# A change to a kernel

A Trainium2 kernel in Tile. Each change is traced through the code before it is run; then its result is given, and at the end why.

## The inputs

From the reference program:

~~~python
kernel_name = 'mk_sandwich_d2_jaxref_r8_893c63'
~~~

The reference program's inputs, by name, type and shape:

~~~text
L0_attn_x: float32 [4, 512, 256]
L0_attn_A_log: float32 [256, 16]
L0_attn_D: float32 [256]
L0_attn_W_xproj: float32 [96, 256]
L0_attn_W_dt: float32 [256, 64]
L0_attn_b_dt: float32 [256]
L0_ffn_gamma: float32 [256]
L0_ffn_beta: float32 [256]
L0_ffn_weight: float32 [256, 256]
L0_ffn_bias: float32 [256]
L0_ffn_alpha: float32 [256]
L1_attn_W_delta: float32 [256, 128]
L1_attn_W_dt: float32 [128, 256]
L1_attn_b_dt: float32 [256]
L1_attn_W_B: float32 [256, 16]
L1_attn_W_C: float32 [256, 16]
L1_attn_A_log: float32 [256, 16]
L1_attn_D: float32 [256]
L1_ffn_gate_w: float32 [16, 256]
L1_ffn_w1: float32 [16, 176, 256]
L1_ffn_w2: float32 [16, 256, 176]
L1_ffn_w3: float32 [16, 176, 256]
L1_ffn_sw1: float32 [352, 256]
L1_ffn_sw2: float32 [256, 352]
L1_ffn_sw3: float32 [352, 256]
~~~

## The kernel

This version passes the check below.

~~~python
from contextlib import ExitStack
import numpy as np
import concourse.bacc as bacc
import concourse.bass as bass
import concourse.tile as tile
from concourse import mybir
from concourse._compat import with_exitstack
from concourse.bass_utils import run_bass_kernel_spmd
from concourse.masks import make_identity
F32 = mybir.dt.float32
BF16 = mybir.dt.bfloat16
I32 = mybir.dt.int32
U32 = mybir.dt.uint32
AF = mybir.ActivationFunctionType
ALU = mybir.AluOpType
AX = mybir.AxisListType
PSUM = bass.MemoryType.PSUM
DRAM = bass.MemoryType.DRAM
P = 128
NB = 4
L = 512
D = 256
NS = 16
TB = L // P
T = NB * L
NE = 16
NI = 176
CI = 88
SI = 352
EPS = 1e-5
ACT_SET_EXP_LN = 6
GROUPS = ((0, 1), (2, 3))
BB_ENG = ("act", "dve", "act", "dve")
P_DVE = (5, 11)
H_BUFS = 3
BB_BUFS = 2
ORDER = ((0, 0), (0, 1), (0, 2), (1, 0), (1, 1), (0, 3), (1, 2), (1, 3))
MID = 1
DIRECT = (((2, 5, 8, 11, 14),) * NB, ((2, 5, 8, 11, 14),) * NB)
P_BUFS = 2
@with_exitstack
def tile_block(
    ctx: ExitStack,
    tc: tile.TileContext,
    x,
    a_A_log,
    a_D,
    a_W_xproj,
    a_W_dt,
    a_b_dt,
    f_gamma,
    f_beta,
    f_weight,
    f_bias,
    f_alpha,
    c_W_delta,
    c_W_dt,
    c_b_dt,
    c_W_B,
    c_W_C,
    c_A_log,
    c_D,
    m_gate,
    m_w1,
    m_w2,
    m_w3,
    m_sw1,
    m_sw2,
    m_sw3,
    out,
):
    nc = tc.nc
    nc.scalar.add_instruction(
        mybir.InstLoadActFuncSet(
            name=nc.get_next_instruction_name(),
            engine=mybir.EngineType.Activation,
            act_func_set_id=ACT_SET_EXP_LN,
        )
    )
    xf = x.flatten_outer_dims()
    of = out.flatten_outer_dims()
    const = ctx.enter_context(tc.tile_pool(name="const", bufs=1))
    work = ctx.enter_context(tc.tile_pool(name="work", bufs=2))
    small = ctx.enter_context(tc.tile_pool(name="small", bufs=4))
    ps = ctx.enter_context(tc.tile_pool(name="ps", bufs=2, space=PSUM))
    psb = ctx.enter_context(tc.tile_pool(name="psb", bufs=2, space=PSUM))
    psy = ctx.enter_context(tc.tile_pool(name="psy", bufs=1, space=PSUM))
    dram = ctx.enter_context(tc.tile_pool(name="dram", bufs=1, space=DRAM))
    def pmo(name):
        return ps.tile([P, 512], F32, tag="mo", name=name)
    def pmm(name):
        return ps.tile([P, 512], F32, tag="mm", name=name)
    xres = const.tile([P, NB * TB, D], F32, tag="xres", name="xres")
    def load_x(b):
        nc.sync.dma_start(
            xres[:, b * TB : (b + 1) * TB, :],
            xf[b * L : (b + 1) * L, :].rearrange("(k p) d -> p k d", p=P),
        )
    load_x(0)
    ident = const.tile([P, P], F32, tag="ident", name="ident")
    make_identity(nc, ident)
    identb = const.tile([P, P], BF16, tag="identb", name="identb")
    nc.vector.tensor_copy(identb, ident)
    zer = const.tile([1, 512], BF16, tag="zer", name="zer")
    nc.gpsimd.memset(zer, 0.0)
    epst = const.tile([P, 1], F32, tag="epst", name="epst")
    nc.gpsimd.memset(epst, EPS)
    def load_cols(src, name, eng):
        t = const.tile([P, 2], F32, tag=name, name=name)
        eng.dma_start(t, src.rearrange("(h p) -> p h", p=P))
        return t
    def load_A(src, name, eng):
        t = const.tile([P, 2, NS], F32, tag=name, name=name)
        eng.dma_start(t, src.rearrange("(h p) n -> p h n", p=P))
        nc.scalar.activation(t, t, AF.Exp)
        nc.vector.tensor_scalar_mul(t, t, -1.0)
        return t
    def stage(shape, name, tag):
        if tag == "wexp":
            return work.tile(shape, F32, tag="xm", name=name, bufs=2)
        if tag == "wexp2":
            return work.tile(shape, F32, tag="w2n", name=name, bufs=1)
        return work.tile(shape, F32, tag="z", name=name, bufs=2)
    wx_n = stage([96, D], "wx_n", "wsmall")
    nc.sync.dma_start(wx_n, a_W_xproj)
    wdt_n = stage([P, 2, 64], "wdt_n", "wsmall")
    nc.sync.dma_start(wdt_n, a_W_dt.rearrange("(h p) r -> p h r", p=P))
    bdt0 = load_cols(a_b_dt, "bdt0", nc.sync)
    A0 = load_A(a_A_log, "A0", nc.sync)
    D0 = load_cols(a_D, "D0", nc.sync)
    wxT = const.tile([P, 2, 96], F32, tag="wxT", name="wxT")
    pt = pmm("pt_wx")
    for c in range(2):
        nc.tensor.transpose(
            pt[:, c * 96 : (c + 1) * 96], wx_n[:, c * P : (c + 1) * P], ident[:96, :96]
        )
    nc.vector.tensor_copy(wxT, pt[:, :192].rearrange("p (c e) -> p c e", c=2))
    wdtT0 = const.tile([64, D], F32, tag="wdtT0", name="wdtT0")
    pt = pmm("pt_wdt")
    for h in range(2):
        nc.tensor.transpose(pt[:64, h * P : (h + 1) * P], wdt_n[:, h, :], ident)
    nc.vector.tensor_copy(wdtT0, pt[:64, :D])
    wdel = const.tile([P, 2, P], F32, tag="wdel", name="wdel")
    wbc = const.tile([P, 2, 2 * NS], F32, tag="wbc", name="wbc")
    wdt1 = const.tile([P, D], F32, tag="wdt1", name="wdt1")
    load_x(1)
    load_x(2)
    load_x(3)
    def ln_stats(srcs, name):
        k = len(srcs)
        st = small.tile([P, TB, 6], F32, tag="st", name=f"st_{name}")
        mv = small.tile([P, TB, 2], F32, tag="mv", name=f"mv_{name}")
        for i, s in enumerate(srcs):
            nc.vector.bn_stats(st[:, i, :], s)
            nc.vector.bn_aggr(mv[:, i, :], st[:, i, :])
        return mv, rstd(mv[:, :k, 1], name, k)
    def rstd(var, name, k):
        r0 = small.tile([P, TB], F32, tag="r0", name=f"r0_{name}")
        nc.scalar.activation(r0[:, :k], var, AF.Ln, bias=epst)
        nc.scalar.activation(r0[:, :k], r0[:, :k], AF.Exp, scale=-0.5)
        t = small.tile([P, TB], F32, tag="nt", name=f"nt_{name}")
        rs = small.tile([P, TB], F32, tag="rs", name=f"rs_{name}")
        nc.vector.scalar_tensor_tensor(t[:, :k], var, EPS, r0[:, :k], ALU.add, ALU.mult)
        nc.vector.tensor_tensor(t[:, :k], t[:, :k], r0[:, :k], ALU.mult)
        nc.vector.tensor_scalar(t[:, :k], t[:, :k], -0.5, 1.5, ALU.mult, ALU.add)
        nc.vector.tensor_tensor(rs[:, :k], r0[:, :k], t[:, :k], ALU.mult)
        return rs
    def ln_apply(dst, src, mv, rs, i):
        nc.vector.tensor_scalar(
            dst, src, mv[:, i, 0:1], rs[:, i : i + 1], ALU.subtract, ALU.mult
        )
    def layernorm(src, name, tag="t4", bufs=3):
        mv, rs = ln_stats([src[:, i, :] for i in range(TB)], name)
        xn = work.tile([P, TB, D], F32, tag=tag, name=f"xn_{name}", bufs=bufs)
        for i in range(TB):
            ln_apply(xn[:, i, :], src[:, i, :], mv, rs, i)
        return xn
    def to_dmajor(xn, name, tag="xnT", copy_eng=("act", "dve")):
        xnT = work.tile([P, 2, L], F32, tag=tag, name=f"{tag}_{name}")
        for h in range(2):
            pt = pmm(f"pt_{name}_{h}")
            for i in range(TB):
                nc.tensor.transpose(
                    pt[:, i * P : (i + 1) * P], xn[:, i, h * P : (h + 1) * P], ident
                )
            if copy_eng[h] == "act":
                nc.scalar.copy(xnT[:, h, :], pt)
            else:
                nc.vector.tensor_copy(xnT[:, h, :], pt)
        return xnT
    def residual_ln(ysb, b, name):
        mv, rs = ln_stats([ysb[:, i, :] for i in range(TB)], name)
        for i in range(TB):
            ln_apply(ysb[:, i, :], ysb[:, i, :], mv, rs, i)
            xi = xres[:, b * TB + i, :]
            nc.vector.tensor_tensor(xi, xi, ysb[:, i, :], ALU.add)
    cdram = dram.tile([2, NB, 2 * NS, L], F32, tag="cdram", name="cdram")
    last_cb = [None]
    class Attn:
        pass
    def attn_prep(l, b):
        s = Attn()
        nm = f"{l}_{b}"
        xb = xres[:, b * TB : (b + 1) * TB, :]
        xn = layernorm(xb, f"a{nm}")
        xnT = to_dmajor(xn, f"a{nm}")
        pj = pmm(f"pj_{nm}")
        if l == 0:
            for c in range(2):
                nc.tensor.matmul(
                    pj[:96, :], wxT[:, c, :], xnT[:, c, :], start=(c == 0), stop=(c == 1)
                )
            pjs = work.tile([96, L], F32, tag="pjs", name=f"pjs_{nm}", bufs=1)
            nc.scalar.copy(pjs, pj[:96, :])
            r_in, wdt, kr = pjs[:64, :], wdtT0, 64
            bc0 = 64
            bcs = pjs
        else:
            for c in range(2):
                nc.tensor.matmul(
                    pj, wdel[:, c, :], xnT[:, c, :], start=(c == 0), stop=(c == 1)
                )
            rs_ = work.tile([P, L], F32, tag="rjs", name=f"rjs_{nm}", bufs=1)
            nc.scalar.copy(rs_, pj)
            pb = pmm(f"pb_{nm}")
            for c in range(2):
                nc.tensor.matmul(
                    pb[:32, :], wbc[:, c, :], xnT[:, c, :], start=(c == 0), stop=(c == 1)
                )
            bcs = work.tile([96, L], F32, tag="pjs", name=f"pjs_{nm}", bufs=1)
            nc.scalar.copy(bcs[:32, :], pb[:32, :])
            r_in, wdt, kr = rs_, wdt1, P
            bc0 = 0
        nc.sync.dma_start(cdram[l, b], bcs[bc0 : bc0 + 2 * NS, :])
        pB = pmm(f"pB_{nm}")
        for i in range(TB):
            nc.tensor.transpose(
                pB[:, i * 32 : (i + 1) * 32],
                bcs[bc0 : bc0 + 32, i * P : (i + 1) * P],
                ident[bc0 : bc0 + 32, bc0 : bc0 + 32],
            )
        s.Btok = work.tile([P, TB, 32], F32, tag="Btok", name=f"Btok_{nm}")
        nc.scalar.copy(s.Btok, pB[:, : TB * 32].rearrange("p (k e) -> p k e", k=TB))
        bdt = bdt0 if l == 0 else bdt1
        s.dtT = work.tile([P, 2, L], F32, tag="dtT", name=f"dtT_{nm}")
        uT = work.tile([P, 2, L], F32, tag="uT", name=f"uT_{nm}", bufs=2)
        s.uT = uT
        for h in range(2):
            pz = pmm(f"pz_{nm}_{h}")
            nc.tensor.matmul(
                pz, wdt[:kr, h * P : (h + 1) * P], r_in, start=True, stop=True
            )
            bh = bdt[:, h : h + 1]
            w = work.tile([P, L], F32, tag="spw", name=f"spw_{nm}_{h}", bufs=1)
            u = work.tile([P, L], F32, tag="spu", name=f"spu_{nm}_{h}", bufs=1)
            dth = s.dtT[:, h, :]
            nc.scalar.activation(w, pz, AF.Abs, bias=bh)
            nc.scalar.activation(w, w, AF.Exp, scale=-1.0)
            nc.scalar.activation(dth, pz, AF.Relu, bias=bh)
            nc.vector.tensor_scalar(u, w, 1.0, None, ALU.add)
            nc.vector.scalar_tensor_tensor(w, u, -1.0, w, ALU.add, ALU.subtract)
            nc.scalar.activation(u, u, AF.Ln)
            nc.vector.tensor_tensor(u, u, w, ALU.subtract)
            nc.vector.tensor_tensor(dth, dth, u, ALU.add)
            nc.vector.tensor_tensor(uT[:, h, :], dth, xnT[:, h, :], ALU.mult)
        s.u = work.tile([P, TB, D], F32, tag="u", name=f"u_{nm}")
        for k in range(2):
            pu = pmm(f"pu_{nm}_{k}")
            for i in range(2):
                for h in range(2):
                    tb = 2 * k + i
                    nc.tensor.transpose(
                        pu[:, i * D + h * P : i * D + (h + 1) * P],
                        uT[:, h, tb * P : (tb + 1) * P],
                        ident,
                    )
            nc.scalar.copy(
                s.u[:, 2 * k : 2 * k + 2, :], pu.rearrange("p (i d) -> p i d", i=2)
            )
        Dl = D0 if l == 0 else D1
        s.xD = xnT
        for h in range(2):
            nc.vector.tensor_scalar_mul(xnT[:, h, :], xnT[:, h, :], Dl[:, h : h + 1])
        s.A = A0 if l == 0 else A1
        return s
    def attn_scan(l, b, s, mid, mid2, fil):
        nm = f"{l}_{b}"
        py = psy.tile([P, TB, D], F32, tag="y", name=f"py_{nm}")
        pyf = py.rearrange("p k d -> p (k d)")
        for k in range(2):
            nc.tensor.matmul(
                pyf[:, k * 512 : (k + 1) * 512],
                zer[:, :P],
                zer,
                start=True,
                stop=False,
                skip_group_check=True,
            )
        def acc(src, h):
            for i in range(TB):
                nc.tensor.matmul(
                    py[:, i, h * P : (h + 1) * P],
                    src[:, i * P : (i + 1) * P],
                    ident,
                    start=False,
                    stop=False,
                    is_transpose=True,
                    skip_group_check=True,
                )
        for h in range(2):
            acc(s.xD[:, h, :], h)
        NCH = 2
        cb = None
        hh2 = [None, None]
        for n in range(NS):
            if n == MID:
                mid()
            if n == 8:
                mid2()
            fil(1)
            if n % NCH == 0:
                cb = work.tile([P, NCH, L], F32, tag="cb", name=f"cb_{nm}_{n}", bufs=3)
                last_cb[0] = nc.sync.dma_start(
                    cb, cdram[l, b, NS + n : NS + n + NCH, :].partition_broadcast(P)
                ).ins
            direct = n in DIRECT[l][b]
            if direct:
                bd = work.tile([P, 2, L], F32, tag="bd", name=f"bd_{nm}_{n}", bufs=2)
                bc = work.tile([P, L], F32, tag="bc", name=f"bc_{nm}_{n}", bufs=2)
                nc.sync.dma_start(bc, cdram[l, b, n, :].partition_broadcast(P))
                nc.gpsimd.tensor_tensor(
                    bd, s.uT, bc[:, None, :].to_broadcast([P, 2, L]), ALU.mult
                )
            else:
                bb = work.tile([P, TB, D], F32, tag="bb", name=f"bb_{nm}_{n}", bufs=BB_BUFS)
                for i in range(TB):
                    sc = s.Btok[:, i, n : n + 1]
                    if BB_ENG[i] == "act":
                        nc.scalar.activation(
                            bb[:, i, :], s.u[:, i, :], AF.Copy, scale=sc
                        )
                    else:
                        nc.vector.tensor_scalar_mul(bb[:, i, :], s.u[:, i, :], sc)
            for h in range(2):
                if n % 2 == 0:
                    hh2[h] = work.tile(
                        [P, 2, L], F32, tag="h", name=f"h_{nm}_{n}_{h}", bufs=H_BUFS
                    )
                pb = psb.tile([P, L], F32, tag="pb", name=f"pb_{nm}_{n}_{h}")
                if direct:
                    a, bx = pb, bd[:, h, :]
                else:
                    for i in range(TB):
                        nc.tensor.transpose(
                            pb[:, i * P : (i + 1) * P],
                            bb[:, i, h * P : (h + 1) * P],
                            ident,
                        )
                    a = work.tile([P, L], F32, tag="a", name=f"a_{nm}_{n}_{h}", bufs=3)
                    bx = pb
                nc.scalar.activation(
                    a, s.dtT[:, h, :], AF.Exp, scale=s.A[:, h, n : n + 1]
                )
                nc.vector.tensor_tensor_scan(
                    hh2[h][:, n % 2, :], a, bx, 0.0, ALU.mult, ALU.add
                )
            if n % 2 == 1:
                for h in range(2):
                    pr = work.tile(
                        [P, 2, L], F32, tag="p", name=f"p_{nm}_{n}_{h}", bufs=P_BUFS
                    )
                    eng = nc.vector if (n - 1 + h) in P_DVE else nc.gpsimd
                    eng.tensor_tensor(pr, hh2[h], cb, ALU.mult)
                    acc(pr[:, 0, :], h)
                    acc(pr[:, 1, :], h)
        ysb = work.tile([P, TB, D], F32, tag="t4", name=f"ysb_{nm}", bufs=3)
        for k in range(2):
            nc.scalar.copy(
                ysb[:, 2 * k : 2 * k + 2, :], py[:, 2 * k : 2 * k + 2, :]
            )
        return ysb
    def ffn0(b):
        nm = f"f{b}"
        xb = xres[:, b * TB : (b + 1) * TB, :]
        mv, rs = ln_stats([xb[:, i, :] for i in range(TB)], nm)
        v2 = small.tile([P, TB], F32, tag="v2", name=f"v2_{nm}")
        nc.vector.tensor_tensor(v2, rs, rs, ALU.mult)
        nc.vector.tensor_tensor(v2, v2, mv[:, :, 1], ALU.mult)
        rs2 = rstd(v2, nm + "i", TB)
        nc.vector.tensor_tensor(rs, rs, rs2, ALU.mult)
        xn = work.tile([P, TB, D], F32, tag="t4", name=f"xn_{nm}", bufs=3)
        for i in range(TB):
            ln_apply(xn[:, i, :], xb[:, i, :], mv, rs, i)
        sT = work.tile([P, 2, L], BF16, tag="sT", name=f"sT_{nm}", bufs=1)
        for h in range(2):
            pt = pmm(f"pt_{nm}_{h}")
            for i in range(TB):
                nc.tensor.transpose(
                    pt[:, i * P : (i + 1) * P], xn[:, i, h * P : (h + 1) * P], ident
                )
            nc.scalar.activation(
                sT[:, h, :], pt, AF.Sign, bias=fbet[:, h : h + 1], scale=fgam[:, h : h + 1]
            )
        ysb = work.tile([P, TB, D], F32, tag="t4", name=f"ysb_{nm}", bufs=3)
        for k in range(2):
            po = pmm(f"po_{nm}_{k}")
            for i in range(2):
                tb = 2 * k + i
                for c in range(2):
                    nc.tensor.matmul(
                        po[:, i * D : (i + 1) * D],
                        sT[:, c, tb * P : (tb + 1) * P],
                        swT[:, c, :],
                        start=(c == 0),
                        stop=(c == 1),
                    )
            yk = ysb[:, 2 * k : 2 * k + 2, :]
            nc.vector.tensor_tensor(
                yk,
                po.rearrange("p (i d) -> p i d", i=2),
                fbias[:, None, :].to_broadcast([P, 2, D]),
                ALU.add,
            )
            nc.vector.tensor_tensor(
                yk, yk, falph[:, None, :].to_broadcast([P, 2, D]), ALU.mult
            )
        residual_ln(ysb, b, nm + "o")
    def prep_ffn0():
        g = load_cols(f_gamma, "fgam", nc.sync)
        be = load_cols(f_beta, "fbet", nc.sync)
        bi = const.tile([P, D], F32, tag="fbias", name="fbias")
        nc.sync.dma_start(bi, f_bias.partition_broadcast(P))
        al = const.tile([P, D], F32, tag="falph", name="falph")
        nc.sync.dma_start(al, f_alpha.partition_broadcast(P))
        wn = stage([P, 2, D], "fw_n", "wsmall")
        nc.sync.dma_start(wn, f_weight.rearrange("(h p) i -> p h i", p=P))
        st = small.tile([P, 2, 6], F32, tag="fst", name="fst", bufs=1)
        mv = small.tile([P, 2, 2], F32, tag="fmv", name="fmv", bufs=1)
        sg = work.tile([P, 2, D], BF16, tag="sT", name="fsg", bufs=1)
        for h in range(2):
            nc.vector.bn_stats(st[:, h, :], wn[:, h, :])
            nc.vector.bn_aggr(mv[:, h, :], st[:, h, :])
            nc.vector.tensor_scalar(
                wn[:, h, :], wn[:, h, :], mv[:, h, 0:1], None, ALU.subtract
            )
            nc.scalar.activation(sg[:, h, :], wn[:, h, :], AF.Sign)
        w = const.tile([P, 2, D], BF16, tag="swT", name="swT")
        for c in range(2):
            pt = ps.tile([P, 1024], BF16, tag="mm", name=f"pt_fw{c}")
            for h in range(2):
                nc.tensor.transpose(
                    pt[:, h * P : (h + 1) * P], sg[:, h, c * P : (c + 1) * P], identb
                )
            nc.vector.tensor_copy(w[:, c, :], pt[:, :D])
        return g, be, bi, al, w
    def prep_attn1():
        b = load_cols(c_b_dt, "bdt1", nc.sync)
        A = load_A(c_A_log, "A1", nc.sync)
        d = load_cols(c_D, "D1", nc.sync)
        nc.sync.dma_start(wdel, c_W_delta.rearrange("(h p) r -> p h r", p=P))
        nc.sync.dma_start(wbc[:, :, :NS], c_W_B.rearrange("(h p) n -> p h n", p=P))
        nc.sync.dma_start(wbc[:, :, NS:], c_W_C.rearrange("(h p) n -> p h n", p=P))
        nc.sync.dma_start(wdt1, c_W_dt)
        return b, A, d
    s00 = attn_prep(0, 0)
    fgam, fbet, fbias, falph, swT = prep_ffn0()
    bdt1, A1, D1 = prep_attn1()
    gT = const.tile([P, 2, NE], F32, tag="gT", name="gT")
    w13d = dram.tile([NE, P, 2 * SI], F32, tag="w13d", name="w13d")
    w2d = dram.tile([NE, CI, 2 * D], F32, tag="w2d", name="w2d")
    s13 = const.tile([P, 2, 2, SI], F32, tag="s13", name="s13")
    s2T = const.tile([P, 3, D], F32, tag="s2T", name="s2T")
    SCH = ((0, 128), (128, 128), (256, 96))
    def prep_gate():
        g = stage([NE, D], "g_n", "wsmall")
        nc.sync.dma_start(g, m_gate)
        pt = pmm("pt_g")
        for c in range(2):
            nc.tensor.transpose(
                pt[:, c * NE : (c + 1) * NE], g[:, c * P : (c + 1) * P], ident[:NE, :NE]
            )
        nc.vector.tensor_copy(gT, pt[:, : 2 * NE].rearrange("p (c e) -> p c e", c=2))
    def prep_expert(e):
        wn = stage([CI, 4, D], f"wn{e}", "wexp")
        nc.sync.dma_start(wn[:, 0:2, :], m_w1[e].rearrange("(k p) d -> p k d", p=CI))
        nc.sync.dma_start(wn[:, 2:4, :], m_w3[e].rearrange("(k p) d -> p k d", p=CI))
        w2n = stage([P, 2, NI], f"w2n{e}", "wexp2")
        nc.sync.dma_start(w2n, m_w2[e].rearrange("(h p) i -> p h i", p=P))
        wt = work.tile([P, 2, SI], F32, tag="w13", name=f"w13s{e}", bufs=3)
        w2t = work.tile([CI, 2, D], F32, tag="w2", name=f"w2s{e}", bufs=3)
        for c in range(2):
            pt = pmo(f"pt_w{e}_{c}")
            for k in range(4):
                nc.tensor.transpose(
                    pt[:, k * CI : (k + 1) * CI],
                    wn[:, k, c * P : (c + 1) * P],
                    ident[:CI, :CI],
                )
            if c == 0:
                nc.scalar.copy(wt[:, c, :], pt[:, :SI])
            else:
                nc.vector.tensor_copy(wt[:, c, :], pt[:, :SI])
        pt = pmo(f"pt_w2{e}")
        for k in range(2):
            for h in range(2):
                nc.tensor.transpose(
                    pt[:CI, k * D + h * P : k * D + (h + 1) * P],
                    w2n[:, h, k * CI : (k + 1) * CI],
                    ident,
                )
        nc.scalar.copy(w2t, pt[:CI, :].rearrange("p (k d) -> p k d", k=2))
        nc.sync.dma_start(w13d[e], wt.rearrange("p c f -> p (c f)"))
        nc.sync.dma_start(w2d[e], w2t.rearrange("p c f -> p (c f)"))
    def prep_shared():
        for w, src in ((0, m_sw1), (1, m_sw3)):
            wn = stage([P, 3, D], f"sn{w}", "wexp")
            nc.sync.dma_start(
                wn[:, 0:2, :], src[0:256, :].rearrange("(k p) d -> p k d", p=P)
            )
            nc.sync.dma_start(wn[:96, 2, :], src[256:352, :])
            for c in range(2):
                pt = pmo(f"pt_s{w}_{c}")
                for k, (o, n) in enumerate(SCH):
                    nc.tensor.transpose(
                        pt[:, o : o + n], wn[:n, k, c * P : (c + 1) * P], ident[:n, :n]
                    )
                nc.vector.tensor_copy(s13[:, c, w, :], pt[:, :SI])
        wn = stage([P, 2, SI], "sn2", "wexp")
        nc.sync.dma_start(wn, m_sw2.rearrange("(h p) i -> p h i", p=P))
        for k, (o, n) in enumerate(SCH):
            pt = pmo(f"pt_s2_{k}")
            for h in range(2):
                nc.tensor.transpose(
                    pt[:n, h * P : (h + 1) * P], wn[:, h, o : o + n], ident
                )
            nc.vector.tensor_copy(s2T[:n, k, :], pt[:n, :D])
    iota16 = const.tile([P, NE], F32, tag="iota16", name="iota16")
    nc.gpsimd.iota(
        iota16,
        [[1, NE]],
        base=0,
        channel_multiplier=0,
        allow_small_or_imprecise_dtypes=True,
    )
    tri = const.tile([P, P], BF16, tag="tri", name="tri")
    ones = const.tile([P, P], BF16, tag="ones", name="ones")
    nc.gpsimd.memset(ones, 1.0)
    nc.gpsimd.affine_select(
        tri,
        ones,
        pattern=[[1, P]],
        compare_op=ALU.is_gt,
        fill=0.0,
        base=0,
        channel_multiplier=-1,
    )
    NTMAX = max(len(g) * L * 2 // P + NE - 1 for g in GROUPS)
    iota128 = const.tile([1, NTMAX], F32, tag="iota128", name="iota128")
    nc.gpsimd.iota(
        iota128,
        [[P, NTMAX]],
        base=0,
        channel_multiplier=0,
        allow_small_or_imprecise_dtypes=True,
    )
    onesf = const.tile([P, NE], F32, tag="onesf", name="onesf")
    nc.gpsimd.memset(onesf, 1.0)
    xs_d, ys_d = [], []
    zrow = const.tile([P, D], F32, tag="zrow", name="zrow")
    nc.gpsimd.memset(zrow, 0.0)
    for gi, g in enumerate(GROUPS):
        nt = len(g) * L * 2 // P + NE - 1
        xd = dram.tile([nt * P, D], F32, tag=f"xs{gi}", name=f"xs{gi}")
        yd = dram.tile([nt * P, D], F32, tag=f"ys{gi}", name=f"ys{gi}")
        xs_d.append(xd)
        ys_d.append(yd)
    zero_ins = {}
    def after(later, earlier):
        tc.add_manual_dep(
            later.ins,
            earlier.ins.name,
            mybir.DependencyInfo(mybir.DependencyClass.Sync, mybir.DependencyReason.DATA),
            reason="rows of the slot buffer",
        )
    def zero_slots(gi):
        nt = len(GROUPS[gi]) * L * 2 // P + NE - 1
        with tc.issue_after(last_cb[0]):
            zero_ins[gi] = nc.sync.dma_start(
                xs_d[gi].rearrange("(k p) d -> p k d", p=P),
                zrow[:, None, :].to_broadcast([P, nt, D]),
            )
    def moe_pre(b, st):
        nm = f"m{b}"
        xb = xres[:, b * TB : (b + 1) * TB, :]
        xn = layernorm(xb, nm, tag="xm", bufs=2)
        st.xn[b] = xn
        tT = to_dmajor(xn, nm, tag="xnT")
        pl = pmm(f"pl_{nm}")
        for i in range(TB):
            for c in range(2):
                nc.tensor.matmul(
                    pl[:, i * NE : (i + 1) * NE],
                    tT[:, c, i * P : (i + 1) * P],
                    gT[:, c, :],
                    start=(c == 0),
                    stop=(c == 1),
                )
        j0 = st.bs.index(b) * TB
        lg = st.lg[:, j0 : j0 + TB, :]
        nc.vector.tensor_copy(lg, pl[:, : TB * NE].rearrange("p (k e) -> p k e", k=TB))
        for i in range(TB):
            nc.vector.max(st.m8[:, j0 + i, :], lg[:, i, :])
            nc.vector.max_index(st.i8[:, j0 + i, :], st.m8[:, j0 + i, :], lg[:, i, :])
        return tT
    def shared(b, tT):
        nm = f"s{b}"
        hT = work.tile([P, 3, L], F32, tag="shT", name=f"shT_{nm}", bufs=1)
        for k, (o, n) in enumerate(SCH):
            p1 = pmo(f"p1_{nm}_{k}")
            p3 = pmo(f"p3_{nm}_{k}")
            for w, pp in ((0, p1), (1, p3)):
                for c in range(2):
                    nc.tensor.matmul(
                        pp[:n, :],
                        s13[:, c, w, o : o + n],
                        tT[:, c, :],
                        start=(c == 0),
                        stop=(c == 1),
                    )
            g = hT[:n, k, :]
            nc.scalar.activation(g, p1[:n, :], AF.Exp, scale=-1.0)
            nc.scalar.activation(g, g, AF.Ln, bias=1.0)
            nc.scalar.activation(g, g, AF.Exp, scale=-1.0)
            nc.vector.tensor_tensor(g, p1[:n, :], g, ALU.mult)
            nc.vector.tensor_tensor(g, p3[:n, :], g, ALU.mult)
        z = work.tile([P, TB, D], F32, tag="z", name=f"z_{nm}", bufs=2)
        for k2 in range(2):
            pz = pmo(f"pzz_{nm}_{k2}")
            for i in range(2):
                tb = 2 * k2 + i
                for k, (o, n) in enumerate(SCH):
                    nc.tensor.matmul(
                        pz[:, i * D : (i + 1) * D],
                        hT[:n, k, tb * P : (tb + 1) * P],
                        s2T[:n, k, :],
                        start=(k == 0),
                        stop=(k == 2),
                    )
            nc.scalar.copy(
                z[:, 2 * k2 : 2 * k2 + 2, :], pz.rearrange("p (i d) -> p i d", i=2)
            )
        return z
    class Moe:
        pass
    def moe_group(gi):
        st = Moe()
        st.bs = list(GROUPS[gi])
        st.nb = len(st.bs)
        st.xn = {}
        J = st.nb * TB
        st.J = J
        st.lg = work.tile([P, J, NE], F32, tag="lg", name=f"lg{gi}", bufs=1)
        st.m8 = work.tile([P, J, 8], F32, tag="m8", name=f"m8{gi}", bufs=1)
        st.i8 = work.tile([P, J, 8], U32, tag="i8", name=f"i8{gi}", bufs=1)
        st.z = {}
        st.scat = []
        return st
    def moe_route(gi, st):
        J = st.J
        nt = J * 2 + NE - 1
        mx = st.m8[:, :, 0:1]
        ex = work.tile([P, J, NE], F32, tag="ex", name=f"ex{gi}", bufs=1)
        nc.vector.tensor_tensor(ex, st.lg, mx.to_broadcast([P, J, NE]), ALU.subtract)
        nc.scalar.activation(ex, ex, AF.Exp)
        sm = work.tile([P, J], F32, tag="sm", name=f"sm{gi}", bufs=1)
        nc.vector.reduce_sum(sm, ex, axis=AX.X)
        nc.vector.reciprocal(sm, sm)
        st.w = work.tile([P, J, 2], F32, tag="wk", name=f"wk{gi}", bufs=2)
        nc.vector.tensor_tensor(
            st.w, st.m8[:, :, 0:2], mx.to_broadcast([P, J, 2]), ALU.subtract
        )
        nc.scalar.activation(st.w, st.w, AF.Exp)
        nc.vector.tensor_tensor(
            st.w, st.w, sm[:, :, None].to_broadcast([P, J, 2]), ALU.mult
        )
        fi = work.tile([P, J, 2], F32, tag="fi", name=f"fi{gi}", bufs=1)
        nc.vector.tensor_copy(fi, st.i8[:, :, 0:2])
        oh = work.tile([P, J, 2, NE], F32, tag="oh", name=f"oh{gi}", bufs=1)
        nc.vector.tensor_tensor(
            oh,
            iota16[:, None, None, :].to_broadcast([P, J, 2, NE]),
            fi[:, :, :, None].to_broadcast([P, J, 2, NE]),
            ALU.is_equal,
        )
        mk = work.tile([P, J, NE], BF16, tag="mk", name=f"mk{gi}", bufs=1)
        nc.vector.tensor_tensor(mk, oh[:, :, 0, :], oh[:, :, 1, :], ALU.add)
        cm = work.tile([P, J, NE], BF16, tag="cm", name=f"cm{gi}", bufs=1)
        nc.vector.tensor_copy(cm[:, 0, :], mk[:, 0, :])
        for j in range(1, J):
            nc.vector.tensor_tensor(cm[:, j, :], cm[:, j - 1, :], mk[:, j, :], ALU.add)
        pr = pmm(f"pr{gi}")
        for j in range(J):
            sl = pr[:, j * NE : (j + 1) * NE]
            nc.tensor.matmul(sl, tri, mk[:, j, :], start=True, stop=(j == 0))
            if j:
                nc.tensor.matmul(sl, ones, cm[:, j - 1, :], start=False, stop=True)
        pc = pmm(f"pc{gi}")
        nc.tensor.matmul(pc[:, :NE], ones, cm[:, J - 1, :], start=True, stop=True)
        ci = work.tile([P, NE], I32, tag="ci", name=f"ci{gi}", bufs=1)
        nc.vector.tensor_scalar(ci, pc[:, :NE], 127.0, None, ALU.add)
        nc.vector.tensor_scalar(
            ci, ci, 7, 7, ALU.arith_shift_right, ALU.logical_shift_left
        )
        pad = work.tile([P, NE], F32, tag="pad", name=f"pad{gi}", bufs=1)
        nc.vector.tensor_copy(pad, ci)
        bend = work.tile([P, NE], F32, tag="bend", name=f"bend{gi}", bufs=1)
        nc.vector.tensor_tensor_scan(bend, onesf, pad, 0.0, ALU.mult, ALU.add)
        nc.vector.tensor_tensor(pad, bend, pad, ALU.subtract)
        pos = work.tile([P, J, NE], F32, tag="ex", name=f"pos{gi}", bufs=1)
        nc.vector.tensor_tensor(
            pos,
            pr[:, : J * NE].rearrange("p (j e) -> p j e", j=J),
            pad[:, None, :].to_broadcast([P, J, NE]),
            ALU.add,
        )
        nc.vector.tensor_tensor(
            oh, oh, pos[:, :, None, :].to_broadcast([P, J, 2, NE]), ALU.mult
        )
        nc.vector.reduce_sum(fi, oh, axis=AX.X)
        st.slot = work.tile([P, J, 2], U32, tag="slot", name=f"slot{gi}", bufs=2)
        nc.vector.tensor_copy(st.slot, fi)
        cmp = work.tile([1, nt, NE], F32, tag="shT", name=f"cmp{gi}", bufs=1)
        nc.vector.tensor_tensor(
            cmp,
            bend[0:1, None, :].to_broadcast([1, nt, NE]),
            iota128[:, :nt, None].to_broadcast([1, nt, NE]),
            ALU.is_le,
        )
        te = work.tile([1, nt], F32, tag="te", name=f"te{gi}", bufs=1)
        nc.vector.reduce_sum(te, cmp, axis=AX.X)
        st.te = work.tile([1, nt], I32, tag="tei", name=f"tei{gi}", bufs=2)
        nc.vector.tensor_scalar(st.te, te, float(NE - 1), None, ALU.min)
        for j in range(J):
            b = st.bs[j // TB]
            for k in range(2):
                sc = nc.gpsimd.indirect_dma_start(
                    xs_d[gi],
                    bass.IndirectOffsetOnAxis(ap=st.slot[:, j, k : k + 1], axis=0),
                    st.xn[b][:, j % TB, :],
                    None,
                )
                tc.declare_no_dep(sc.ins, group=f"sc{gi}", reason="rows are distinct")
                tc.add_to_no_dep_group(f"sc{gi}", sc.ins)
                after(sc, zero_ins[gi])
                st.scat.append(sc)
    def moe_tile(gi, st, i, tail):
        nm = f"t{gi}_{i}"
        xe = work.tile([P, D], F32, tag="xe", name=f"xe_{nm}", bufs=2)
        ld = nc.sync.dma_start(xe, xs_d[gi][i * P : (i + 1) * P, :])
        for sc in st.scat:
            after(ld, sc)
        e = nc.sync.value_load(st.te[0:1, i : i + 1], min_val=0, max_val=NE - 1)
        wt = work.tile([P, 2, SI], F32, tag="w13", name=f"w13_{nm}", bufs=3)
        nc.sync.dma_start(
            wt.rearrange("p c f -> p (c f)"),
            w13d[bass.ds(e, 1)].rearrange("a p f -> (a p) f"),
        )
        w2t = work.tile([CI, 2, D], F32, tag="w2", name=f"w2_{nm}", bufs=3)
        nc.sync.dma_start(
            w2t.rearrange("p c f -> p (c f)"),
            w2d[bass.ds(e, 1)].rearrange("a p f -> (a p) f"),
        )
        if tail and i % 4 == 2:
            pa = pmm(f"pa_{nm}")
            pc = pmm(f"pc_{nm}")
        elif tail and i % 4 == 1:
            pa = psb.tile([P, L], F32, tag="pb", name=f"pa_{nm}")
            pc = psb.tile([P, L], F32, tag="pb", name=f"pc_{nm}")
        elif tail and i % 4 == 3:
            py = psy.tile([P, TB, D], F32, tag="y", name=f"pac_{nm}")
            pa = py[:, 0:2, :].rearrange("p k d -> p (k d)")
            pc = py[:, 2:4, :].rearrange("p k d -> p (k d)")
        else:
            pa = pmo(f"pa_{nm}")
            pc = pmo(f"pc_{nm}")
        pt = pa[:, :D]
        pt2 = pa[:, D:]
        ph = pc
        po = pc
        for c in range(2):
            nc.tensor.transpose(
                pt[:, c * P : (c + 1) * P], xe[:, c * P : (c + 1) * P], ident
            )
        xeT = work.tile([P, 2, P], F32, tag="xeT", name=f"xeT_{nm}", bufs=3)
        nc.scalar.copy(xeT, pt[:, :D].rearrange("p (c t) -> p c t", c=2))
        for c in range(2):
            nc.tensor.matmul(
                ph[:, :SI],
                xeT[:, c, :],
                wt[:, c, :],
                start=(c == 0),
                stop=(c == 1),
            )
        g = work.tile([P, NI], F32, tag="ge", name=f"ge_{nm}", bufs=2)
        nc.scalar.activation(g, ph[:, :NI], AF.Exp, scale=-1.0)
        nc.scalar.activation(g, g, AF.Ln, bias=1.0)
        nc.scalar.activation(g, g, AF.Exp, scale=-1.0)
        nc.vector.tensor_tensor(g, ph[:, :NI], g, ALU.mult)
        nc.vector.tensor_tensor(g, ph[:, NI:SI], g, ALU.mult)
        for c in range(2):
            nc.tensor.transpose(
                pt2[:CI, c * P : (c + 1) * P], g[:, c * CI : (c + 1) * CI], ident
            )
        hT = work.tile([CI, 2, P], F32, tag="hTe", name=f"hTe_{nm}", bufs=2)
        nc.scalar.copy(hT, pt2[:CI, :D].rearrange("p (c t) -> p c t", c=2))
        for c in range(2):
            nc.tensor.matmul(
                po[:, :D],
                hT[:, c, :],
                w2t[:, c, :],
                start=(c == 0),
                stop=(c == 1),
            )
        ye = work.tile([P, D], F32, tag="ye", name=f"ye_{nm}", bufs=2)
        nc.scalar.copy(ye, po[:, :D])
        nc.sync.dma_start(ys_d[gi][i * P : (i + 1) * P, :], ye)
    def moe_combine(gi, st, b):
        nm = f"c{b}"
        z = st.z[b]
        j0 = st.bs.index(b) * TB
        for i in range(TB):
            gs = []
            for k in range(2):
                g = work.tile([P, D], F32, tag=f"gy{k}", name=f"gy{k}_{nm}_{i}", bufs=2)
                nc.gpsimd.indirect_dma_start(
                    g,
                    None,
                    ys_d[gi],
                    bass.IndirectOffsetOnAxis(ap=st.slot[:, j0 + i, k : k + 1], axis=0),
                )
                gs.append(g)
            for k in range(2):
                nc.vector.scalar_tensor_tensor(
                    z[:, i, :],
                    gs[k],
                    st.w[:, j0 + i, k : k + 1],
                    z[:, i, :],
                    ALU.mult,
                    ALU.add,
                )
        residual_ln(z, b, nm)
        nc.sync.dma_start(
            of[b * L : (b + 1) * L, :].rearrange("(k p) d -> p k d", p=P),
            xres[:, b * TB : (b + 1) * TB, :],
        )
    prep = {(0, 0): s00}
    groups = [moe_group(gi) for gi in range(len(GROUPS))]
    of_batch = {b: gi for gi, g in enumerate(GROUPS) for b in g}
    order = ORDER
    pend = []
    fill = []
    def filler(k):
        for _ in range(min(k, len(fill))):
            fill.pop(0)()
    def next_prep(idx):
        if idx + 1 < len(order):
            l, b = order[idx + 1]
            if (l, b) not in prep:
                prep[(l, b)] = attn_prep(l, b)
    def extra(idx):
        if idx == 0:
            prep_gate()
            prep_shared()
        if idx < 4:
            for e in range(4 * idx, 4 * idx + 4):
                prep_expert(e)
        if idx in (1, 2):
            zero_slots(idx - 1)
    for idx, (l, b) in enumerate(order):
        def mid(idx=idx):
            while pend:
                pend.pop(0)()
            next_prep(idx)
        def mid2(idx=idx):
            extra(idx)
        ysb = attn_scan(l, b, prep.pop((l, b)), mid, mid2, filler)
        def post(l=l, b=b, ysb=ysb):
            residual_ln(ysb, b, f"a{l}_{b}")
            if l == 0:
                ffn0(b)
            else:
                gi = of_batch[b]
                st = groups[gi]
                tT = moe_pre(b, st)
                st.z[b] = shared(b, tT)
                if b == GROUPS[gi][-1]:
                    moe_route(gi, st)
                    for i in range(st.J * 2 + NE - 1):
                        fill.append(lambda i=i: moe_tile(gi, st, i, gi == len(GROUPS) - 1))
                    for bb_ in st.bs:
                        fill.append(lambda b=bb_: moe_combine(gi, st, b))
        pend.append(post)
    while pend:
        pend.pop(0)()
    filler(len(fill))
_INS = (
    "L0_attn_x",
    "L0_attn_A_log",
    "L0_attn_D",
    "L0_attn_W_xproj",
    "L0_attn_W_dt",
    "L0_attn_b_dt",
    "L0_ffn_gamma",
    "L0_ffn_beta",
    "L0_ffn_weight",
    "L0_ffn_bias",
    "L0_ffn_alpha",
    "L1_attn_W_delta",
    "L1_attn_W_dt",
    "L1_attn_b_dt",
    "L1_attn_W_B",
    "L1_attn_W_C",
    "L1_attn_A_log",
    "L1_attn_D",
    "L1_ffn_gate_w",
    "L1_ffn_w1",
    "L1_ffn_w2",
    "L1_ffn_w3",
    "L1_ffn_sw1",
    "L1_ffn_sw2",
    "L1_ffn_sw3",
)
def kernel(**inputs):
    arrays = {k: np.ascontiguousarray(np.asarray(inputs[k])) for k in _INS}
    nc = bacc.Bacc("TRN2", target_bir_lowering=False, num_devices=1)
    aps = [
        nc.dram_tensor(
            k, list(arrays[k].shape), mybir.dt.from_np(arrays[k].dtype), kind="ExternalInput"
        ).ap()
        for k in _INS
    ]
    out = nc.dram_tensor("out_0_dram", [NB, L, D], F32, kind="ExternalOutput").ap()
    with tile.TileContext(nc) as tc:
        tile_block(tc, *aps, out)
    res = run_bass_kernel_spmd(nc, [arrays], core_ids=[0])
    return res.results[0]["out_0_dram"]
TC_ARGS = {"schedule_with_timeline_sim": True}
~~~

## The check

Each version is built for the chip and then run in the instruction-level simulator with its race detector on. The run must end, and the outputs must be finite and agree with the reference within bounds. A version can fail by a data race, a semaphore race, a deadlock, NaN or inf, wrong values, a read of memory that it has not written, or a refusal by the build. The simulator fills memory that was never written with NaN and refuses most reads of bytes that still belong to an earlier tile. Tile gives a tile its slot at its first write; tiles of one tag take their slots in the order in which the code first writes them, while other ready work may be reordered; a deadlock over slots is found when the kernel is built.

## Change 1, to the kernel above

~~~diff
--- before.py
+++ after.py
@@ -33,6 +33,7 @@
 BB_ENG = ("act", "dve", "act", "dve")
 P_DVE = (5, 11)
 H_BUFS = 3
+W_BUFS = 3
 BB_BUFS = 2
 ORDER = ((0, 0), (0, 1), (0, 2), (1, 0), (1, 1), (0, 3), (1, 2), (1, 3))
 MID = 1
@@ -82,12 +83,15 @@
     const = ctx.enter_context(tc.tile_pool(name="const", bufs=1))
     work = ctx.enter_context(tc.tile_pool(name="work", bufs=2))
     small = ctx.enter_context(tc.tile_pool(name="small", bufs=4))
-    ps = ctx.enter_context(tc.tile_pool(name="ps", bufs=2, space=PSUM))
+    ps = ctx.enter_context(tc.tile_pool(name="ps", bufs=1, space=PSUM))
+    psm = ctx.enter_context(tc.tile_pool(name="psm", bufs=1, space=PSUM))
     psb = ctx.enter_context(tc.tile_pool(name="psb", bufs=2, space=PSUM))
     psy = ctx.enter_context(tc.tile_pool(name="psy", bufs=1, space=PSUM))
     dram = ctx.enter_context(tc.tile_pool(name="dram", bufs=1, space=DRAM))
-    def pmo(name):
-        return ps.tile([P, 512], F32, tag="mo", name=name)
+    def pmo(name, wide=False):
+        t = psm.tile([P, 2, 512], F32, tag="mo2", name=name)
+        t = t.rearrange("p a b -> p (a b)")
+        return t if wide else t[:, :512]
     def pmm(name):
         return ps.tile([P, 512], F32, tag="mm", name=name)
     xres = const.tile([P, NB * TB, D], F32, tag="xres", name="xres")
@@ -319,7 +323,7 @@
                 mid2()
             fil(1)
             if n % NCH == 0:
-                cb = work.tile([P, NCH, L], F32, tag="cb", name=f"cb_{nm}_{n}", bufs=3)
+                cb = work.tile([P, NCH, L], F32, tag="cb", name=f"cb_{nm}_{n}", bufs=2)
                 last_cb[0] = nc.sync.dma_start(
                     cb, cdram[l, b, NS + n : NS + n + NCH, :].partition_broadcast(P)
                 ).ins
@@ -391,7 +395,7 @@
         xn = work.tile([P, TB, D], F32, tag="t4", name=f"xn_{nm}", bufs=3)
         for i in range(TB):
             ln_apply(xn[:, i, :], xb[:, i, :], mv, rs, i)
-        sT = work.tile([P, 2, L], BF16, tag="sT", name=f"sT_{nm}", bufs=1)
+        sT = work.tile([P, 2, L], BF16, tag="rjs", name=f"sT_{nm}", bufs=1)
         for h in range(2):
             pt = pmm(f"pt_{nm}_{h}")
             for i in range(TB):
@@ -436,7 +440,7 @@
         nc.sync.dma_start(wn, f_weight.rearrange("(h p) i -> p h i", p=P))
         st = small.tile([P, 2, 6], F32, tag="fst", name="fst", bufs=1)
         mv = small.tile([P, 2, 2], F32, tag="fmv", name="fmv", bufs=1)
-        sg = work.tile([P, 2, D], BF16, tag="sT", name="fsg", bufs=1)
+        sg = work.tile([P, 2, D], BF16, tag="rjs", name="fsg", bufs=1)
         for h in range(2):
             nc.vector.bn_stats(st[:, h, :], wn[:, h, :])
             nc.vector.bn_aggr(mv[:, h, :], st[:, h, :])
@@ -486,8 +490,8 @@
         nc.sync.dma_start(wn[:, 2:4, :], m_w3[e].rearrange("(k p) d -> p k d", p=CI))
         w2n = stage([P, 2, NI], f"w2n{e}", "wexp2")
         nc.sync.dma_start(w2n, m_w2[e].rearrange("(h p) i -> p h i", p=P))
-        wt = work.tile([P, 2, SI], F32, tag="w13", name=f"w13s{e}", bufs=3)
-        w2t = work.tile([CI, 2, D], F32, tag="w2", name=f"w2s{e}", bufs=3)
+        wt = work.tile([P, 2, SI], F32, tag="w13", name=f"w13s{e}", bufs=W_BUFS)
+        w2t = work.tile([CI, 2, D], F32, tag="w2", name=f"w2s{e}", bufs=W_BUFS)
         for c in range(2):
             pt = pmo(f"pt_w{e}_{c}")
             for k in range(4):
@@ -616,8 +620,9 @@
         nm = f"s{b}"
         hT = work.tile([P, 3, L], F32, tag="shT", name=f"shT_{nm}", bufs=1)
         for k, (o, n) in enumerate(SCH):
-            p1 = pmo(f"p1_{nm}_{k}")
-            p3 = pmo(f"p3_{nm}_{k}")
+            p13 = pmo(f"p1_{nm}_{k}", True)
+            p1 = p13[:, :512]
+            p3 = p13[:, 512:]
             for w, pp in ((0, p1), (1, p3)):
                 for c in range(2):
                     nc.tensor.matmul(
@@ -753,77 +758,90 @@
                 tc.add_to_no_dep_group(f"sc{gi}", sc.ins)
                 after(sc, zero_ins[gi])
                 st.scat.append(sc)
-    def moe_tile(gi, st, i, tail):
+    def moe_pair(gi, st, i, kk, tail):
         nm = f"t{gi}_{i}"
-        xe = work.tile([P, D], F32, tag="xe", name=f"xe_{nm}", bufs=2)
-        ld = nc.sync.dma_start(xe, xs_d[gi][i * P : (i + 1) * P, :])
+        xe = work.tile([P, 2, D], F32, tag="xe", name=f"xe_{nm}", bufs=2)
+        ld = nc.sync.dma_start(
+            xe[:, :kk, :],
+            xs_d[gi][i * P : (i + kk) * P, :].rearrange("(k p) d -> p k d", p=P),
+        )
         for sc in st.scat:
             after(ld, sc)
-        e = nc.sync.value_load(st.te[0:1, i : i + 1], min_val=0, max_val=NE - 1)
-        wt = work.tile([P, 2, SI], F32, tag="w13", name=f"w13_{nm}", bufs=3)
-        nc.sync.dma_start(
-            wt.rearrange("p c f -> p (c f)"),
-            w13d[bass.ds(e, 1)].rearrange("a p f -> (a p) f"),
-        )
-        w2t = work.tile([CI, 2, D], F32, tag="w2", name=f"w2_{nm}", bufs=3)
-        nc.sync.dma_start(
-            w2t.rearrange("p c f -> p (c f)"),
-            w2d[bass.ds(e, 1)].rearrange("a p f -> (a p) f"),
-        )
+        wts, w2s = [], []
+        for k in range(kk):
+            e = nc.sync.value_load(
+                st.te[0:1, i + k : i + k + 1], min_val=0, max_val=NE - 1
+            )
+            wt = work.tile([P, 2, SI], F32, tag="w13", name=f"w13_{nm}_{k}", bufs=W_BUFS)
+            nc.sync.dma_start(
+                wt.rearrange("p c f -> p (c f)"),
+                w13d[bass.ds(e, 1)].rearrange("a p f -> (a p) f"),
+            )
+            w2t = work.tile([CI, 2, D], F32, tag="w2", name=f"w2_{nm}_{k}", bufs=W_BUFS)
+            nc.sync.dma_start(
+                w2t.rearrange("p c f -> p (c f)"),
+                w2d[bass.ds(e, 1)].rearrange("a p f -> (a p) f"),
+            )
+            wts.append(wt)
+            w2s.append(w2t)
         if tail and i % 4 == 2:
             pa = pmm(f"pa_{nm}")
-            pc = pmm(f"pc_{nm}")
-        elif tail and i % 4 == 1:
-            pa = psb.tile([P, L], F32, tag="pb", name=f"pa_{nm}")
-            pc = psb.tile([P, L], F32, tag="pb", name=f"pc_{nm}")
-        elif tail and i % 4 == 3:
-            py = psy.tile([P, TB, D], F32, tag="y", name=f"pac_{nm}")
-            pa = py[:, 0:2, :].rearrange("p k d -> p (k d)")
-            pc = py[:, 2:4, :].rearrange("p k d -> p (k d)")
+            pc = psy.tile([P, TB, D], F32, tag="y", name=f"pc_{nm}")
+            pc = pc.rearrange("p (k a) d -> p k (a d)", k=2)
         else:
-            pa = pmo(f"pa_{nm}")
-            pc = pmo(f"pc_{nm}")
-        pt = pa[:, :D]
-        pt2 = pa[:, D:]
-        ph = pc
-        po = pc
-        for c in range(2):
-            nc.tensor.transpose(
-                pt[:, c * P : (c + 1) * P], xe[:, c * P : (c + 1) * P], ident
-            )
-        xeT = work.tile([P, 2, P], F32, tag="xeT", name=f"xeT_{nm}", bufs=3)
-        nc.scalar.copy(xeT, pt[:, :D].rearrange("p (c t) -> p c t", c=2))
-        for c in range(2):
-            nc.tensor.matmul(
-                ph[:, :SI],
-                xeT[:, c, :],
-                wt[:, c, :],
-                start=(c == 0),
-                stop=(c == 1),
-            )
-        g = work.tile([P, NI], F32, tag="ge", name=f"ge_{nm}", bufs=2)
-        nc.scalar.activation(g, ph[:, :NI], AF.Exp, scale=-1.0)
-        nc.scalar.activation(g, g, AF.Ln, bias=1.0)
-        nc.scalar.activation(g, g, AF.Exp, scale=-1.0)
-        nc.vector.tensor_tensor(g, ph[:, :NI], g, ALU.mult)
-        nc.vector.tensor_tensor(g, ph[:, NI:SI], g, ALU.mult)
-        for c in range(2):
-            nc.tensor.transpose(
-                pt2[:CI, c * P : (c + 1) * P], g[:, c * CI : (c + 1) * CI], ident
-            )
-        hT = work.tile([CI, 2, P], F32, tag="hTe", name=f"hTe_{nm}", bufs=2)
-        nc.scalar.copy(hT, pt2[:CI, :D].rearrange("p (c t) -> p c t", c=2))
-        for c in range(2):
-            nc.tensor.matmul(
-                po[:, :D],
-                hT[:, c, :],
-                w2t[:, c, :],
-                start=(c == 0),
-                stop=(c == 1),
-            )
-        ye = work.tile([P, D], F32, tag="ye", name=f"ye_{nm}", bufs=2)
-        nc.scalar.copy(ye, po[:, :D])
-        nc.sync.dma_start(ys_d[gi][i * P : (i + 1) * P, :], ye)
+            pa = ps.tile([P, 512], F32, tag="mo", name=f"pa_{nm}")
+            pc = psm.tile([P, 2, 512], F32, tag="mo2", name=f"pc_{nm}")
+        for k in range(kk):
+            for c in range(2):
+                o = (2 * k + c) * P
+                nc.tensor.transpose(
+                    pa[:, o : o + P], xe[:, k, c * P : (c + 1) * P], ident
+                )
+        xeT = work.tile([P, 2, 2, P], F32, tag="xeT", name=f"xeT_{nm}", bufs=2)
+        nc.scalar.copy(
+            xeT[:, :kk], pa[:, : kk * D].rearrange("p (k c t) -> p k c t", k=kk, c=2)
+        )
+        for k in range(kk):
+            for c in range(2):
+                nc.tensor.matmul(
+                    pc[:, k, :SI],
+                    xeT[:, k, c, :],
+                    wts[k][:, c, :],
+                    start=(c == 0),
+                    stop=(c == 1),
+                )
+        g = work.tile([P, 2, NI], F32, tag="ge", name=f"ge_{nm}", bufs=2)
+        gk = g[:, :kk, :]
+        nc.scalar.activation(gk, pc[:, :kk, :NI], AF.Exp, scale=-1.0)
+        nc.scalar.activation(gk, gk, AF.Ln, bias=1.0)
+        nc.scalar.activation(gk, gk, AF.Exp, scale=-1.0)
+        nc.vector.tensor_tensor(gk, pc[:, :kk, :NI], gk, ALU.mult)
+        nc.vector.tensor_tensor(gk, pc[:, :kk, NI:SI], gk, ALU.mult)
+        for k in range(kk):
+            for c in range(2):
+                o = (2 * k + c) * P
+                nc.tensor.transpose(
+                    pa[:CI, o : o + P], g[:, k, c * CI : (c + 1) * CI], ident
+                )
+        hT = work.tile([CI, 2, 2, P], F32, tag="hTe", name=f"hTe_{nm}", bufs=2)
+        nc.scalar.copy(
+            hT[:, :kk], pa[:CI, : kk * D].rearrange("p (k c t) -> p k c t", k=kk, c=2)
+        )
+        for k in range(kk):
+            for c in range(2):
+                nc.tensor.matmul(
+                    pc[:, k, :D],
+                    hT[:, k, c, :],
+                    w2s[k][:, c, :],
+                    start=(c == 0),
+                    stop=(c == 1),
+                )
+        ye = work.tile([P, 2, D], F32, tag="ye", name=f"ye_{nm}", bufs=1)
+        nc.scalar.copy(ye[:, :kk, :], pc[:, :kk, :D])
+        nc.sync.dma_start(
+            ys_d[gi][i * P : (i + kk) * P, :].rearrange("(k p) d -> p k d", p=P),
+            ye[:, :kk, :],
+        )
     def moe_combine(gi, st, b):
         nm = f"c{b}"
         z = st.z[b]
@@ -895,8 +913,13 @@
                 st.z[b] = shared(b, tT)
                 if b == GROUPS[gi][-1]:
                     moe_route(gi, st)
-                    for i in range(st.J * 2 + NE - 1):
-                        fill.append(lambda i=i: moe_tile(gi, st, i, gi == len(GROUPS) - 1))
+                    nt = st.J * 2 + NE - 1
+                    for i in range(0, nt, 2):
+                        fill.append(
+                            lambda i=i: moe_pair(
+                                gi, st, i, min(2, nt - i), gi == len(GROUPS) - 1
+                            )
+                        )
                     for bb_ in st.bs:
                         fill.append(lambda b=bb_: moe_combine(gi, st, b))
         pend.append(post)
~~~

### Trace

1. The diff, hunk by hunk.
   - A constant `W_BUFS = 3` is added.
   - Pool `ps` goes from bufs=2 to bufs=1. A new PSUM pool `psm` (bufs=1) holds tag `mo2`, [P,2,512] F32. `pmo` now draws from `mo2`, and `pmm` keeps tag `mm` in `ps`.
   - `cb` goes from 3 to 2 buffers.
   - `sT` and `fsg` move from tag `sT` to tag `rjs` (bufs=1).
   - Expert staging `w13` and `w2` take `W_BUFS`.
   - `shared` uses the two halves of one wide `pmo` tile as `p1` and `p3`.
   - `moe_tile` becomes `moe_pair`, handling up to two slot tiles. Its PSUM comes from `mm`+`y`, or `mo`+`mo2`, and `xe`, `xeT`, `ge`, `hTe` and `ye` get new shapes.
   - The fill list steps by 2 over `nt`.

2. PSUM total. The old pools used `mo` 2 + `mm` 2 + `pb` 2 + `y` 2 = 8 banks, since `y` is 4*256*4 = 4096 B. The new pools use `mm` 1 + `mo` 1 + `mo2` 2 + `pb` 2 + `y` 2 = 8 banks. The Trainium skill's PSUM page gives 8 banks of 2 KiB per partition, so the set fits exactly.

3. SBUF total in bytes per partition.
   - The const pool is about 36,450, with `xres` 16,384, `s13` 5,632 and `s2T` 3,072 the largest.
   - The work pool is about 173,350: `xm` 8,192, `w2n` 1,408, `z` 8,192, `t4` 12,288, `xnT` 8,192, `pjs`+`rjs` 4,096, `Btok` 1,024, `dtT`+`uT`+`u` 24,576, `spw`+`spu` 4,096, `cb` 8,192, `bd` 8,192, `bc` 4,096, `bb` 8,192, `h` 12,288, `a` 6,144, `p` 8,192, `w13` 8,448, `w2` 6,144, `shT` 6,144, routing tiles about 4,000, `xe` 4,096, `xeT` 4,096, `ge` 2,816, `hTe` 4,096, `ye` 2,048, `gy0`+`gy1` 4,096.
   - The small pool is about 1,000.
   - The sum is near 210,800, against about 208 KiB. It fits, narrowly. Relative to the old code the growth is under 500 B.

4. `pmm` with one slot: does any user hold one `mm` tile while first writing another? The callers, in turn:
   - `to_dmajor`: `pt` for h=0 is transposed into and copied out before h=1 is written. No overlap.
   - `attn_prep`, l=0: `pj` is copied to `pjs`, then `pB` is copied to `Btok`, then each `pz` is read by Abs and Relu, and each `pu` is copied. None of these reads depends on a later `mm` tile.
   - `attn_prep`, l=1: `pj` is copied into `rs_` before `pb` is written.
   - `ffn0` and `prep_ffn0`: each tile is consumed in its own trip. The BF16 tile [P,1024] is 2 KiB, one bank.
   - `moe_pre`: `pl` is copied into `lg`.
   - `moe_route` remains, and needs its own step.

5. `moe_route` is untouched by the diff. It writes `pr = pmm(f"pr{gi}")` with J = 8 groups of matmuls using `tri` and `ones`. Then `pc = pmm(f"pc{gi}")` is first written by `nc.tensor.matmul(pc[:, :NE], ones, cm[:, J - 1, :], start=True, stop=True)`. Both are tag `mm` of `ps`, and `pmm` passes no `bufs`, so the pool's 1 applies.

6. When can `pr` be released? Its last reader is the `pos` instruction: `nc.vector.tensor_tensor(pos, pr[:, : J * NE].rearrange(...), pad[:, None, :]..., ALU.add)`. That instruction also reads `pad`, which is `bend` minus the earlier `pad`. `bend` is a scan over `pad`, `pad` is a copy of `ci`, and `ci` comes from `nc.vector.tensor_scalar(ci, pc[:, :NE], 127.0, ...)`. So `pos` needs `pc` to have been written.

7. The cycle: `pc`'s matmul needs the only `mm` slot; the slot needs `pr` released; the release needs `pos`; `pos` needs `pad`; `pad` needs `ci`; `ci` needs `pc`'s matmul. With two slots the old code held `pr` in one and `pc` in the other. Could reordering help? If `pc` were written first, its reader `ci` would free the slot before `pr`. But tiles of one tag take slots in code order, and `pr` comes first. No other tile in between frees anything. The cycle exists for gi=0 and gi=1 alike, and does not depend on data.

8. `shared`: `p13` takes the single `mo2` slot, two banks; `p1` is in bank 0 and `p3` in bank 1. The groups' `start=True` matmuls clear separate 2 KiB zero regions, so neither disturbs the other. The next k waits for the reads of both halves, which depend on no later `mo2` tile. `pzz` follows likewise. This closes.

9. `moe_pair` bounds: nt = 31, so i = 0,2,...,30, with kk=2 until i=30, where kk=1. At i=0, `pa` holds four 128-column transposes, filling 512 columns. `pc[:, k, :SI]` uses 352 of 512 columns in bank k. At i=30 every read uses `:kk`, so the unwritten second halves are never read. The later `pc[:, k, :D]` overwrites after `gk`'s reads of `pc`, tracked through the tile.

10. Weights: a pair holds two `w13` and two `w2` tiles of 3 slots. The third and fourth allocations wait only on the earlier pair's matmuls, which need nothing later. The tail's `mm`+`y` pair is taken after the last scan has been traced, and its `pa` is consumed before another `mm` tile is needed.

11. `rjs` with one slot: `fsg` ends at the transposes of `prep_ffn0`. `sT` ends at the `po` matmuls, and `rs_` ends at the `pz` matmuls. No one of these needs a later `rjs` tile. `cb` with two slots: each `cb` is read at odd n by the `pr` products before the slot is needed two chunks on, so no cycle arises.

12. Weighing: memory fits, and the pair body's banks, shapes and partial last trip hold up. The fault of steps 5 to 7 is certain on every schedule: `moe_route` needs two live `mm` tiles and the pool now has one. The forecast is a slot deadlock, found while the kernel is built.

Verdict before the run: it deadlocks (chance of passing: 3 in 100).

### Result

The version deadlocked.

~~~text
DeadlockException: Deadlock detected!
Tile pc0_4367 (needed by I-4368, InstMatmult from kernel.py::713) is waiting for a slot of tag 'mm' of pool 'ps' (bufs=1); all of that tag's slots are held by pr0_4351.
Tile py_1_3_6749 (needed by I-6750, InstMatmult from kernel.py::295) is waiting for a slot of tag 'y' of pool 'psy' (bufs=1); all of that tag's slots are held by py_1_2_5871.
If the tiles on a line above must be live at the same time, raise bufs= for their tag or give some of them another tag.
  line 966, in kernel: with tile.TileContext(nc) as tc:
~~~

## Trying a fix

Steps 5 to 7 found this: `pc0_4367` waits for the one `mm` slot, held by `pr0_4351`. The blocked `pc` also stalls the later preparation feeding `py_1_2_5871`, hence the `y` line. Both results must be live, so the counts go into spare columns of `pr`.

~~~diff
--- before.py
+++ after.py
@@ -710,5 +710,5 @@
             if j:
                 nc.tensor.matmul(sl, ones, cm[:, j - 1, :], start=False, stop=True)
-        pc = pmm(f"pc{gi}")
+        pc = pr[:, J * NE : (J + 1) * NE]
         nc.tensor.matmul(pc[:, :NE], ones, cm[:, J - 1, :], start=True, stop=True)
         ci = work.tile([P, NE], I32, tag="ci", name=f"ci{gi}", bufs=1)
~~~

`pc` no longer asks for a slot. With J = 8 the prefix sums fill columns 0 to 127 and the counts 128 to 143 of 512. Every earlier group in `pr` is closed, and the new start clears bits, not data, so `pos` still reads its sums. No space is added. The remaining risk is a fault in `moe_pair` or the narrow SBUF total that the deadlock hid; it looks modest. Chance of passing: 87 in 100.

The patched version passed the check.

The run confirms that, for the check, placing the counts in `pr` cures the fault; the patched version was not run on a chip. The reading of the `y` line as a consequence is borne out too, since that line went without an edit to `psy`. The patch gives up only a separate bank for the counts and keeps the change. Drawing `pc` from `pmo` is another place, untested.

## Why change 1 failed

The rule comes from the stated check and the message: tiles that must be live together need that many slots. `moe_route` has the same two `pmm` calls in the passing kernel, where the pool's `bufs=2` protected them. Sharing the bank is safe for the finished sums, since a later `start=True` clears bits there and not data, as the Trainium skill's PSUM page states.

On a chip. The build stops while the instructions are being ordered, so no program exists and nothing reaches a chip.

The trace in hindsight. The forecast before the first run was right, by the true cause: steps 5 to 7 decide the case and hold.

Step 10 is false in "The third and fourth allocations wait only on the earlier pair's matmuls": with `W_BUFS = 3` and two tiles per pair, the third allocation of group 0 takes the remaining slot, last used by the expert staging; the fourth is the first to wait on the earlier pair. This makes no cycle. Step 4's list of `mm` users is not complete: it leaves out `pt_wx`, `pt_wdt` and `prep_gate`, whose tiles are each copied out without need of a later `mm` tile.

The message's second line, on tag `y`, was not foreseen, and it went away with the first. The patched version keeps the pair body, the shared `rjs` tag and the two `cb` slots, so its pass shows that the narrow SBUF sum of step 3 fits and that the tiles of steps 8 to 11 close no cycle and pass the check.

To carry over. When a pool's default `bufs` is lowered, visit every function that takes a tile of its tags, unedited ones included, and check whether more tiles of one tag than the new `bufs` must be live at once. With one slot, that is the case when a second tile must be written before the first one's last read.
